# A change to a kernel

A Trainium2 kernel in raw Bass. Each change is traced through the code before it is run; then its result is given, and at the end why.

## The inputs

From the reference program:

~~~python
kernel_name = 'mk_vit_tower_cls_d1_tok_img768_r4_5011b3'
~~~

The reference program's inputs, by name, type and shape:

~~~text
x: float32 [32, 1, 96, 96]
cls_tok: float32 [1, 1, 192]
L0_tok_W: float32 [192, 256]
L0_attn_ln1_w: float32 [192]
L0_attn_ln1_b: float32 [192]
L0_attn_ln2_w: float32 [192]
L0_attn_ln2_b: float32 [192]
L0_attn_decay: float32 [192]
L0_attn_first: float32 [192]
L0_attn_Wk_a: float32 [192, 192]
L0_attn_Wv_a: float32 [192, 192]
L0_attn_Wr_a: float32 [192, 192]
L0_attn_Wo_a: float32 [192, 192]
L0_attn_Wk_f: float32 [768, 192]
L0_attn_Wv_f: float32 [192, 768]
L0_attn_Wr_f: float32 [192, 192]
L0_ffn_router_w: float32 [16, 192]
L0_ffn_router_b: float32 [16]
L0_ffn_corr_bias: float32 [16]
L0_ffn_gWg: float32 [16, 192, 96]
L0_ffn_gbg: float32 [16, 96]
L0_ffn_gWu: float32 [16, 192, 96]
L0_ffn_gbu: float32 [16, 96]
L0_ffn_gWd: float32 [16, 96, 192]
L0_ffn_gbd: float32 [16, 192]
L0_ffn_sWg: float32 [192, 192]
L0_ffn_sbg: float32 [192]
L0_ffn_sWu: float32 [192, 192]
L0_ffn_sbu: float32 [192]
L0_ffn_sWd: float32 [192, 192]
L0_ffn_sbd: float32 [192]
~~~

## The kernel

This version passes the check below. Parts that the changes do not touch are left out, as marked.

~~~python
from contextlib import ExitStack
import concourse.bass as bass
from concourse import mybir
F32, F32R = mybir.dt.float32, mybir.dt.float32r
ALU, ACT = mybir.AluOpType, mybir.ActivationFunctionType
AXX = mybir.AxisListType.X
BATCH, SIDE, PATCH, C = 32, 6, 16, 192
T = SIDE * SIDE + 1
PIX = PATCH * PATCH
HID = 4 * C
UPS = HID // 128
EXPERTS, INNER, EGROUPS, TOPG, TOPK = 16, 96, 4, 2, 4
EPG = EXPERTS // EGROUPS
ECH = EXPERTS * INNER // 128
SCH = 2
UNITS = SCH + ECH
# ... lines 17 to 23 stand in the diff
CROW = HALF
CPAD = CROW + EXPERTS + 1
# ... lines 26 to 31 left out
        self.tiles = -(-self.n // 128)
        self.tp = -(-self.n // self.tiles // 2) * 2
# ... lines 34 to 36 left out
        self.rounds = len(self.banks)
# ... lines 38 to 40 left out
GROUP = [Group(0, 6), Group(6, 10), Group(16, 10), Group(26, 6)]
LAST = len(GROUP) - 1
N = max(g.n for g in GROUP)
TP = max(g.tp for g in GROUP)
TILES = max(g.tiles for g in GROUP)
WK = N + N // 2
# ... lines 47 to 53 stand in the diff
    yield ("router", 128, 2, EXPERTS, True)
    yield ("sgu", 128, 2, 2 * C, True)
    yield from ((f"egu{i}", 128, 2, 512, True) for i in range(ECH // 2))
WHOLE = [("tok", 128, 2), ("o", 128, 2), ("down", 128, UPS), ("sd", 128, SCH), ("ed", 128, ECH)]
PIECES = list(_pieces())
PIECE_AT = {p[0]: n for n, p in enumerate(PIECES)}
RING, RING_COLS = 4, 2 * 512
PERIODS = ECH // 3
# ... lines 62 to 68 stand in the diff
    with ctx:
        def sb(name, shape, dt=F32):
            return ctx.enter_context(nc.sbuf_tensor(name, shape, dt))
        def pb(name, shape):
            return ctx.enter_context(nc.psum_tensor(name, shape, F32))
        def sem(name):
            return ctx.enter_context(nc.semaphore(name))
        per_group = {}
        def counted(name, n):
            s = sem(name)
            per_group[s] = n
            return s
        def at(s, g, n):
            return g * per_group[s] + n
# ... lines 83 to 87 left out
        def since(engine, s, g):
            if g:
# ... lines 90 to 95 stand in the diff
        gates = sb("gates", [128, ECH, N])
# ... lines 97 to 109 left out
        before = router_rows[:, 2 * EXPERTS:].rearrange("p (i j) -> p i j", j=EGROUPS)
        dec = sb("dec", [128, WK + 1])
        nothing, spare_v = sb("nothing", [128, len(PIECES)]), sb("spare_v", [128, 4 * len(GROUP)])
        minus_half = sb("minus_half", [TP, 2, TILES])
        minus_ident = sb("minus_ident", [128, 128], F32R)
        still = sb("still", [128, 256])
        pat = sb("pat", [128, 2, N])
# ... lines 117 to 149 left out
        act, hid, hid_s = sb("act", [128, 2, N]), sb("hid", [128, 2, N]), sb("hid_s", [128, N])
        relu, mix_hid = sb("relu", [128, N]), sb("mix_hid", [128, 2, N])
        sc, sfc = (sb(n, [TP, TILES, EXPERTS]) for n in ("sc", "sfc"))
        kept, left = (sb(n, [TP, TILES, SLOTS]) for n in ("kept", "left"))
# ... lines 154 to 156 left out
        top8, wanted = (sb(n, [TP, TILES, 8]) for n in ("top8", "wanted"))
# ... lines 158 to 160 left out
        PQ = pb("PQ", [128, 512])
# ... lines 162 to 170 left out
        def front_banks(g):
            return [PX, PX] if shared_bank(g) else [(PG if g else PF)[:, k, :] for k in range(2)]
# ... lines 173 to 176 left out
        raw_in = [sem(f"raw_in{i}") for i in range(RING)]
        hi_done, lo_done = sem("hi_done"), sem("lo_done")
        pe_low, act_low = sem("pe_low"), sem("act_low")
        consts_in = sem("consts_in")
        consts_done, pool_set = sem("consts_done"), sem("pool_set")
        setup_v = sem("setup_v")
        whole_in = {name: sem(f"in_{name}") for name, _, _ in WHOLE}
        var_ready, pool_rstd, rstd_ready, norm_ready, pe_transposed, act_high, act_full, stack_ready = (
            [None, *(counted(f"{n}{i}", k[i - 1] if isinstance(k, tuple) else k) for i in (1, 2, 3))] for n, k in (
# ... lines 186 to 191 stand in the diff
        pe_kvr = counted("pe_kvr", 5)
# ... lines 193 to 195 left out
        exp_out = counted("exp_out", 6)
        top_ready, pe_sub, sub_done = sem("top_ready"), sem("pe_sub"), sem("sub_done")
# ... lines 198 to 200 left out
        x1_ready = counted("x1_ready", 1)
        front_step = [sem(f"front_step{g}") for g in range(len(GROUP))]
# ... lines 203 to 206 left out
        act_square = counted("act_square", UPS)
        pe_mix = counted("pe_mix", UPS)
# ... lines 209 to 212 left out
        mid_step = [sem(f"mid_step{g}") for g in range(len(GROUP))]
# ... lines 214 to 216 left out
        gates_in = [sem(f"gates_in{j}") for j in range(PERIODS)]
        pe_gate = counted("pe_gate", UNITS)
        pe_value = counted("pe_value", UNITS - 1)
        act_silu = counted("act_silu", UNITS)
        mul_done = counted("mul_done", UNITS)
        hid_ready = counted("hid_ready", ECH)
        pe_down = counted("pe_down", UNITS)
        out_ready = counted("out_ready", 1)
        out_stored = [sem(f"out_stored{g}") for g in range(len(GROUP))]
# ... lines 226 to 244 left out
        def _(sp):
            def piece(n):
                name, prt, slots, cols, _ = PIECES[n]
                if n >= RING:
                    split(sp, n - RING + 1)
                sp.dma_start(raw[n % RING][0:prt, 0:slots * cols],
# ... lines 251 to 256 stand in the diff
            def gates_across(g):
                n = GROUP[g].n
                sp.wait_ge(act_cT, at(act_cT, g, 1))
                sp.dma_start(A["c_rows"][g, :, 0:n], hid_s[CROW:CROW + EXPERTS, 0:n]).then_inc(c_out, 16)
                sp.wait_ge(c_out, at(c_out, g, 16))
                if g == 0:
                    split(sp, len(PIECES))
                for j in range(PERIODS):
                    if g:
                        sp.wait_ge(hid_ready, at(hid_ready, g - 1, 3 * (j + 1)))
                    for chunk, a, b, e in SPANS:
                        expert = 4 * j + e
                        sp.dma_start(gates[a:b, 3 * j + chunk, 0:n],
                                     A["c_rows"][g, expert:expert + 1, 0:n].broadcast_to([b - a, n])).then_inc(gates_in[j], 16)
            def store(g):
                G = GROUP[g]
                sp.wait_ge(out_ready, at(out_ready, g, 1))
                for t in range(G.tiles):
# ... lines 275 to 297 stand in the diff
            patches(3)
# ... lines 299 to 305 left out
            for g in range(len(GROUP)):
# ... lines 307 to 313 stand in the diff
                pool.wait_ge(pool_set, n + 1)
            def root(n, g, cols):
                G = GROUP[g]
                pool.wait_ge(var_ready[n], at(var_ready[n], g, 2 if n == 1 else 1))
                nc.gpsimd.tensor_tensor(small[n]["rstd"][0:G.tp, 0:cols, 0:G.tiles], small[n]["var"][0:G.tp, 0:cols, 0:G.tiles],
                                        minus_half[0:G.tp, 0:cols, 0:G.tiles], ALU.pow).then_inc(pool_rstd[n], 1)
# ... lines 320 to 333 left out
        def act_norm_rows(act_e, g, n, x, col=0):
            G = GROUP[g]
            since(act_e, pe_transposed[n], g)
            for t in range(G.tiles):
                last = nc.scalar.activation(norm[n][0:G.tp, t, :], x[0:G.tp, t, :], ACT.Identity,
                                            bias=small[n]["shift"][0:G.tp, col, t:t + 1], scale=small[n]["rstd"][0:G.tp, col, t:t + 1])
            last.then_inc(norm_ready[n], 1)
        def act_stack(act_e, g, n, k, P):
# ... lines 342 to 347 stand in the diff
                                         scale=ln_w[part, n - 1, k:k + 1]).then_inc(done, 1)
            else:
                nc.scalar.activation(stack(n, g)[part, k, 0:G.n], P[k][part, 0:G.n], ACT.Copy).then_inc(act_high[n], 1)
# ... lines 351 to 363 stand in the diff
            for k in range(2):
                act_stack(act_e, g, 1, k, P)
                yield f"tr1{'ab'[k]}"
            if g == 0:
                act_e.wait_ge(consts_done, 1)
            tail = G.blocks[1]
            def tails(dst, low, high):
# ... lines 371 to 378 stand in the diff
            tails(K, lower, lower)
            yield "kt"
# ... lines 381 to 387 left out
            act_e.wait_ge(pe_kvr, at(pe_kvr, g, 3))
            nc.scalar.activation(V[:, 0:G.n], P[0][:, 0:G.n], ACT.Copy).then_inc(act_kvr, 1)
            yield "v"
            act_e.wait_ge(pe_kvr, at(pe_kvr, g, 4))
            tails(R, lower, upper)
            yield "rt"
            act_e.wait_ge(pe_kvr, at(pe_kvr, g, 5))
            nc.scalar.activation(R[:, 0:G.n], P[0][:, 0:G.n], ACT.Copy).then_inc(act_kvr, 1)
            yield "r"
            act_e.wait_ge(exp_in, at(exp_in, g, 1))
            nc.scalar.activation(new_sums(0, G.wk), new_sums(0, G.wk), ACT.Exp).then_inc(exp_out, 1)
# ... lines 399 to 403 left out
            last.then_inc(exp_out, 1)
            yield "expe"
            for i, a in enumerate(exponents(G)):
# ... lines 407 to 412 left out
                nc.scalar.activation(a, src, ACT.Exp).then_inc(exp_out, 1)
                yield f"w{i}"
            act_e.wait_ge(act_kvr, at(act_kvr, g, 6))
            nc.scalar.activation(R[:, 0:G.wk], R[:, 0:G.wk], ACT.Exp, scale=-1.0).then_inc(exp_out, 1)
            yield "wr"
        def act_first_rows(act_e, g):
# ... lines 419 to 424 left out
            last.then_inc(act_x0, 1)
# ... lines 426 to 428 left out
        def act_mid(act_e, g):
# ... lines 430 to 442 left out
            for m in range(UPS):
# ... lines 444 to 446 left out
                else:
                    act_e.wait_ge(act_square, at(act_square, g, m))
                nc.scalar.activation(relu[:, 0:G.n], PQ[:, 0:G.n], ACT.Relu).then_inc(act_relu, 1)
                act_e.wait_ge(act_relu, at(act_relu, g, m + 1))
                if m >= 2:
                    act_e.wait_ge(pe_mix, at(pe_mix, g, m - 1))
                elif m == 0:
                    since(act_e, pe_mix, g)
                nc.scalar.activation(mix_hid[:, m % 2, 0:G.n], relu[:, 0:G.n], ACT.Square).then_inc(act_square, 1)
                yield f"mix{m}"
# ... lines 457 to 464 stand in the diff
            act_e.wait_ge(logits_ready, at(logits_ready, g, 1))
# ... lines 466 to 469 left out
        def act_experts(act_e, g):
            G = GROUP[g]
            for n in range(UNITS):
# ... lines 473 to 479 left out
                nc.scalar.activation(act[128 - gate:128, n % 2, 0:G.n], PG[0:gate, gate_bank(n), 0:G.n], ACT.Silu, bias=bias).then_inc(act_silu, 1)
                yield f"e{n}"
        def act_gates(act_e, g):
            G = GROUP[g]
            act_e.wait_ge(pe_cT, at(pe_cT, g, 1))
            if g == 0:
                act_e.wait_ge(pool_set, CONSTANTS)
            else:
                act_e.wait_ge(pe_down, at(pe_down, g - 1, 2))
                act_e.wait_ge(c_out, at(c_out, g - 1, 16))
            nc.scalar.activation(hid_s[CROW:CPAD, 0:G.n], PQ[CROW:CPAD, 0:G.n], ACT.Copy).then_inc(act_cT, 1)
            yield "cT"
        @block.scalar
        def _(act_e):
            act_e.dma_start(columns[:, :], A["columns"]).then_inc(consts_in, 16)
            act_e.dma_start(router_rows[:, :], A["router_rows"].broadcast_to([TP, 2 * EXPERTS + EGROUPS * EGROUPS])).then_inc(consts_in, 16)
            tracks = tracks_of(act_e, act_high_parts, F=act_front, Z=act_first_rows, M=act_mid, Y=act_experts, C=act_gates)
            advance({**tracks, "L": act_low_parts(act_e)}, ACT_ORDER)
        V_ = nc.vector
        def dve_low_parts(v):
            for n, (name, prt, slots, cols, has_lo) in enumerate(PIECES[:FIRST_EGU]):
# ... lines 501 to 507 stand in the diff
                    V_.memset(nothing[:, n:n + 1], 0.0).then_inc(lo_done, 1)
# ... lines 509 to 512 left out
        def stepper(v, sem, spare):
            count, spares = [0], [0]
            def step(ins):
                count[0] += 1
                ins.then_inc(sem, 1)
            def settle():
                v.wait_ge(sem, count[0])
# ... lines 520 to 526 left out
            return step, settle, do, settle_apart
        def moments(v, steps, g, n, x):
# ... lines 529 to 540 stand in the diff
            for t in range(G.tiles):
                step(V_.bn_aggr(mv[0:G.tp, t, :], stats[0:G.tp, t, :]))
# ... lines 543 to 545 left out
            if n == 1:
                V_.tensor_scalar(var[0:G.tp, 1, 0:G.tiles], mean_sq, 1.0 + EPS, EPS * EPS, ALU.mult, ALU.add).then_inc(var_ready[n], 1)
            V_.tensor_scalar(var[0:G.tp, 0, 0:G.tiles], mean_sq, EPS, None, ALU.add).then_inc(var_ready[n], 1)
            yield f"var{n}"
        def shift_rows(v, g, n, cols):
            G = GROUP[g]
            v.wait_ge(pool_rstd[n], at(pool_rstd[n], g, 1))
            V_.scalar_tensor_tensor(small[n]["shift"][0:G.tp, 0:cols, 0:G.tiles],
                                    small[n]["mv"][0:G.tp, None, 0:G.tiles, 0].broadcast_to([G.tp, cols, G.tiles]), -1.0,
                                    small[n]["rstd"][0:G.tp, 0:cols, 0:G.tiles], ALU.mult, ALU.mult).then_inc(rstd_ready[n], 1)
        def split_low(v, g, n, src):
# ... lines 557 to 565 stand in the diff
                                 ALU.subtract).then_inc(stack_ready[n], 1)
                yield f"tr{n}{'ab'[k]}"
        def dve_front(v, g):
            G, wk = GROUP[g], GROUP[g].wk
            steps = stepper(v, front_step[g], spare_v[:, g:g + 1])
            step, settle, do, settle_apart = steps
# ... lines 572 to 584 left out
            V_.tensor_tensor(new_sums(0, wk), K[:, None, 0:wk].broadcast_to([128, 2, wk]), news, ALU.subtract).then_inc(exp_in, 1)
# ... lines 586 to 599 stand in the diff
            v.wait_ge(act_kf, at(act_kf, g, 1))
            last = V_.tensor_tensor(top[:, 0:wk], mx[:, OWN:OWN + wk], top[:, 0:wk], ALU.max)
            if g < BY_PE:
                last.then_inc(top_ready, 1)
                yield "top1"
            else:
                step(last)
                yield "top1"
                settle()
# ... lines 609 to 629 stand in the diff
            step(V_.tensor_tensor(mx[:, OWN_V:OWN_V + wk], V[:, 0:wk], mx[:, OWN:OWN + wk], ALU.mult))
# ... lines 631 to 634 left out
            yield "sum"
# ... lines 636 to 660 stand in the diff
            rs = (slice(0, G.tp), slice(0, G.tiles))
            V_.tensor_tensor(base[g % 2][rs], h0[g % 2][rs], x1[rs], ALU.add).then_inc(x1_ready, 1)
# ... lines 663 to 665 left out
        def dve_mid(v, g):
# ... lines 667 to 670 left out
            step, settle, do, settle_apart = steps
            v.wait_ge(x1_ready, at(x1_ready, g, 1))
            yield from moments(v, steps, g, 2, x1)
# ... lines 674 to 681 stand in the diff
            for bank, a, b in G.banks:
                step(V_.scalar_tensor_tensor(gate_r[0:tp, a:b, :], gate_r[0:tp, a:b, :], 1.0, rows(PF, G, bank, a, b), ALU.add, ALU.mult))
# ... lines 684 to 694 left out
            parts = PQ[0:tp, 0:tiles * 2 * EXPERTS].rearrange("p (t h e) -> p t h e", h=2, e=EXPERTS)
# ... lines 696 to 698 left out
            V_.tensor_tensor(sc[rs], sc[rs], parts[:, :, 1, :], ALU.add).then_inc(logits_ready, 1)
# ... lines 700 to 733 left out
            if g == 0:
                v.wait_ge(pool_set, CONSTANTS)
# ... lines 736 to 760 left out
            yield "guard"
# ... lines 762 to 769 stand in the diff
        def dve_gated(v, g):
# ... lines 771 to 787 stand in the diff
                yield f"s{n}"
        def dve_weighed(v, g):
            G = GROUP[g]
            for n in range(SCH, UNITS):
                v.wait_ge(mul_done, at(mul_done, g, n + 1))
                v.wait_ge(gates_in[(n - SCH) // 3], 16 * len(SPANS) * (g + 1))
                out = hid[:, n % 2, 0:G.n]
                V_.tensor_tensor(out, out, gates[:, n - SCH, 0:G.n], ALU.mult).then_inc(hid_ready, 1)
                yield f"x{n}"
            v.wait_ge(pe_down, at(pe_down, g, UNITS))
# ... lines 798 to 803 left out
        def _(v):
# ... lines 805 to 809 left out
            v.wait_ge(consts_in, 16 * 2)
# ... lines 811 to 817 left out
            nc.vector.memset(dec[:, 0:WK + 1:T], NEG).then_inc(consts_done, 1)
            v.wait_ge(setup_v, count[0])
            v.wait_ge(consts_done, 1)
            v.wait_ge(pool_set, CONSTANTS)
            advance(tracks_of(v, dve_low_parts, F=dve_front, M=dve_mid, S=dve_gated, X=dve_weighed), DVE_ORDER)
        mm = nc.tensor.matmul
        def need(pe, name):
            split(pe, PIECE_AT[name] + 1)
# ... lines 826 to 842 left out
        def down(G, P, src, w, start, stop):
            for t in range(G.tiles):
# ... lines 845 to 858 stand in the diff
            return last
        def pe_low_parts(pe):
            pe.wait_ge(consts_done, 1)
            for i, (name, _, slots, cols, _) in enumerate(PIECES[FIRST_EGU:]):
                n = FIRST_EGU + i
                for s in range(slots):
# ... lines 865 to 869 left out
                    mm(PA[:, s, 0:cols], minus_ident[:, :], hi[name][:, s, :], start=False, stop=True).then_inc(pe_low, 1)
                    yield f"{name}{'ab'[s]}"
        def pe_heat(pe):
            def spin():
                mm(PQ[:, 0:256], still[:, 0:128], still[:, :], start=True, stop=True, skip_group_check=True)
            pe.wait_ge(pool_set, 1)
# ... lines 876 to 878 left out
            pe.wait_ge(tok_out, 1)
            spin()
            yield "tok"
            pe.wait_ge(front_step[0], 1)
            spin()
            yield "stats0"
            pe.wait_ge(front_step[0], 2)
            spin()
            yield "stats1"
            pe.wait_ge(front_step[0], 4)
# ... lines 889 to 896 left out
            pe.wait_ge(front_step[0], 5)
# ... lines 898 to 901 left out
            pe.wait_ge(front_step[0], 6)
# ... lines 903 to 910 left out
            spin()
# ... lines 912 to 920 stand in the diff
                elif g >= 3:
# ... lines 922 to 931 stand in the diff
                transposed(pe, G, g, 1, k, P[k])
# ... lines 933 to 939 stand in the diff
            yield "k"
            if shared:
# ... lines 942 to 963 stand in the diff
                    for s in (slice(0, min(G.wk, 512)), slice(512, G.wk))[:1 + g]:
                        out = sub_bank(g, i)[:, s]
                        mm(out, ident32, a[:, s], start=True, stop=False, skip_group_check=True)
# ... lines 967 to 974 stand in the diff
                elif 1 <= g < LAST:
# ... lines 976 to 978 left out
                pe_rows(pe, G, o_banks(g)[bank], a, b, [(Zm, whole["o"][:, 0, :]), (Zt[G.n], whole["o"][:, 1, :])]).then_inc(pe_o, 3 - G.rounds)
# ... lines 980 to 1007 stand in the diff
                if m:
# ... lines 1009 to 1013 left out
                transposed(pe, G, g, 3, k, PF[:, k, :])
# ... lines 1015 to 1021 stand in the diff
                mm(out, x[0], router[:, 0, :], start=(t == 0), stop=False, skip_group_check=True)
                mm(out, x[1], router[:, 1, :], start=False, stop=False, skip_group_check=True)
                last = mm(out[:, 0:EXPERTS], x[2], router[:, 0, 0:EXPERTS], start=False, stop=True, skip_group_check=True)
            last.then_inc(pe_router, 1)
# ... lines 1026 to 1033 stand in the diff
                if n < SCH:
# ... lines 1035 to 1043 stand in the diff
                    continue
                pe.wait_ge(mul_done, at(mul_done, g, n))
                from_stack(G, PG[:, 1, 0:G.n], stack3[g % 2], name, slice(first_col + 128, first_col + 256)).then_inc(pe_value, 1)
                yield f"v{n}"
        def pe_downs(pe, g):
# ... lines 1049 to 1055 left out
                pe.wait_ge(out_ready, at(out_ready, g, 0))
            else:
# ... lines 1058 to 1072 stand in the diff
        @block.tensor
        def _(pe):
            tracks = tracks_of(pe, pe_low_parts, F=pe_front, M=pe_mid, G=pe_units, D=pe_downs)
            advance({**tracks, "H": pe_heat(pe)}, PE_ORDER)
COLUMNS = (("ln_w", 4), ("ln_b", 4), ("decay", 2), ("first", 2), ("egb", ECH), ("eub", ECH), ("sgb", SCH), ("sub", SCH), ("ident", 128))
def _order(*parts):
# ... lines 1079 to 1085 stand in the diff
    "M0:up5 W:egu3b M0:mix4 M0:mix5 F2:tr1a W:egu4a W:egu4b F2:tr1b W:egu5a W:egu5b M0:tr3 F1:o0 M0:logits F1:o1 G0:g0",
    "G0:g1 F2:k G0:v1 G0:g2 F2:kt G0:v2 G0:g3 F2:v D0:cT G0:v3 G0:g4 F2:rt D0:d1 M1:tr2 F2:r G0:v4 G0:g5 D0:d0 M1:rf M1:up0",
# ... lines 1088 to 1096 left out
    "G2:v10 D2:d9 G2:g11 G2:v11 D2:d10 G2:g12 G2:v12 D2:d11 G2:g13 G2:v13 D3:cT D2:d12 G3:g0 D2:d13 G3:g1 G3:v1 G3:g2 G3:v2",
    "G3:g3 D3:d1 G3:v3 G3:g4 D3:d0 G3:v4 D3:d2 G3:g5 D3:d3 G3:v5 G3:g6 D3:d4 G3:v6 G3:g7 D3:d5 G3:v7 G3:g8 D3:d6 G3:v8",
# ... lines 1099 to 1105 stand in the diff
    "M0:mix4 F1:wr M0:mix5 F2:ln1 L:egu3b F2:tr1a L:egu4a L:egu4b F2:tr1b M0:ln3 M0:tr3 L:egu5a M0:logits Y0:e0 Y0:e1",
    "L:egu5b F2:k Y0:e2 F2:kt F2:vt F2:kf Y0:e3 F2:v C0:cT M1:ln2 F2:rt Y0:e4 M1:tr2 Y0:e5 F2:r F2:exps M1:rf M1:mix0",
# ... lines 1108 to 1111 left out
    "Y1:e13 C2:cT M3:rf M3:mix0 M3:mix1 Y2:e0 Y2:e1 M3:mix2 M3:mix3 Y2:e2 Y2:e3 Y2:e4 Y2:e5 M3:mix4 Y2:e6 M3:mix5 Y2:e7",
    "Y2:e8 M3:ln3 M3:tr3 Y2:e9 Y2:e10 M3:logits Y2:e11 Y2:e12 Y2:e13 C3:cT Y3:e0 Y3:e1 Y3:e2 Y3:e3 Y3:e4 Y3:e5 Y3:e6 Y3:e7",
# ... lines 1114 to 1120 stand in the diff
    "F1:ab01 F1:ab10 F1:ab11 F2:aggr1 F1:weigh0 F1:weigh1 F1:own F2:var1 F1:sum F1:sum2 F2:ln1 F1:den F1:recip0 M0:gated",
    "M0:h1 M0:stats3 M0:aggr3 M0:var3 F1:recip1 M0:ln3 F1:z F2:tr1a F2:tr1b M0:tr3a M0:tr3b F1:x10 M0:high M0:logits",
# ... lines 1123 to 1151 left out
def kernel(**inputs):
# ... lines 1153 to 1155 left out
    I = {k: np.asarray(v) for k, v in inputs.items()}
    a = {}
    x = I["x"].reshape(BATCH, SIDE, PATCH, SIDE, PATCH).transpose(2, 4, 0, 1, 3)
    pat = np.zeros((PIX, BATCH, T), np.float32)
    pat[..., 1:] = x.reshape(PIX, BATCH, SIDE * SIDE)
# ... lines 1161 to 1169 stand in the diff
    for n in "wb":
        col["ln_" + n] = np.concatenate([_by_channel(I[f"L0_attn_ln{i}_{n}"]) for i in (1, 2)], axis=1)
# ... lines 1172 to 1174 left out
    for name, n, at in (("sgb", "sbg", 0), ("sub", "sbu", 128 - HALF)):
# ... lines 1176 to 1185 left out
    up = _stack(I["L0_attn_Wk_f"])
# ... lines 1187 to 1192 left out
    sd = np.zeros((128, SCH, C), np.float32)
    down = I["L0_ffn_sWd"].reshape(SCH * INNER, C)
# ... lines 1195 to 1206 left out
    A = {k: nc.dram_tensor(f"in_{k}", arrays[f"in_{k}"].shape, F32, kind="ExternalInput").ap() for k in a}
    A["out"] = nc.dram_tensor("out", (BATCH * T, C), F32, kind="ExternalOutput").ap()
    A["c_rows"] = nc.dram_tensor("c_rows", (len(GROUP), EXPERTS, N), F32, kind="Internal").ap()
# ... lines 1210 to 1212 left out
~~~

## The check

Each version is built for the chip and then run in the instruction-level simulator with its race detector on. The run must end, and the outputs must be finite and agree with the reference within bounds. A version can fail by a data race, a semaphore race, a deadlock, NaN or inf, wrong values, a read of memory that it has not written, or a refusal by the build. The simulator fills memory that was never written with NaN and refuses most reads of bytes that still belong to an earlier tile. The race detector takes semaphore waits and drains, with what follows from them, as order. Queue order serves between TensorE's matmuls and transposes, except in the row-tile case below; on another engine it does not order a compute instruction's write after an earlier compute instruction's read, whatever the distance. It also counts as data races, when nothing orders them, two engines on one PSUM bank and 32-partition quadrant, reads included; two matmuls from different row tiles of one tiling mode into one bank and quadrant; and two Pool instructions in which different Q7 cores both read or both write the same 16 partitions, the cores being counted from each operand's start partition. A wait on an engine's compute instruction covers its earlier compute instructions. Most reads of SBUF or PSUM bytes last written under another tensor's name are refused, padding included.

## Change 1, to the kernel above

~~~diff
--- before.py
+++ after.py
@@ -17,7 +17,7 @@
 SCALE = 2.5
 EPS = 1e-5
 NEG = -1e38
-CLS = 33
+CLS = 65
 PAD, TAKEN = -1e30, -2e30
 SLOTS = EXPERTS + 8 - TOPK
 HALF = SCH * INNER - 128
@@ -47,7 +47,6 @@
 WS = WK + 1
 def _pieces():
     yield ("cls", CLS, 1, C, False)
-    yield ("mask", CLS, 1, N, False)
     yield from ((m, 128, 2, cols, True) for m, cols in (("k", 256), ("v", 128), ("r", 256)))
     yield ("rf", 128, 2, C, True)
     yield from ((f"up{i}", 128, 2, HID // 2, True) for i in range(2))
@@ -62,7 +61,7 @@
 FIRST_EGU = PIECE_AT["egu0"]
 SPANS = ((0, 0, 96, 0), (0, 96, 128, 1), (1, 0, 64, 1), (1, 64, 128, 2), (2, 0, 32, 2), (2, 32, 128, 3))
 DOWNS = [1, 0, *range(2, UNITS)]
-CONSTANTS = 10
+CONSTANTS = 13
 BY_PE = 2
 def build(nc, A):
     ctx = ExitStack()
@@ -90,6 +89,7 @@
                 engine.wait_ge(s, at(s, g, 0))
         hi = {p[0]: sb(f"hi_{p[0]}", [p[1], p[2], p[3]], F32R) for p in PIECES if p[0] != "router"}
         lo = {p[0]: sb(f"lo_{p[0]}", [p[1], p[2], p[3]], F32R) for p in PIECES if p[4] and p[0] != "router"}
+        mask = sb("mask", [CLS, N], F32R)
         router = sb("router", [128, 2, 2 * EXPERTS], F32R)
         hi["router"], lo["router"] = router[:, :, 0:EXPERTS], router[:, :, EXPERTS:]
         whole = {name: sb(f"w_{name}", [p, n, C]) for name, p, n in WHOLE}
@@ -186,6 +186,7 @@
                 ("var_ready", (2, 1, 1)), ("pool_rstd", 1), ("rstd_ready", 1), ("norm_ready", 1), ("pe_transposed", 2),
                 ("act_high", 2), ("act_full", 2), ("stack_ready", 2)))
         pat_in = counted("pat_in", 16)
+        pat_first = sem("pat_first")
         pe_tok = counted("pe_tok", 2)
         tok_out = counted("tok_out", 2)
         act_x0 = counted("act_x0", 1)
@@ -251,6 +252,9 @@
                              A[f"w_{name}"]).then_inc(raw_in[n % RING], 16)
             def unsplit(name):
                 sp.dma_start(whole[name][:, :, :], A[f"w_{name}"]).then_inc(whole_in[name], 16)
+            def first_half(k):
+                sp.dma_start(pat[:, k, 0:GROUP[0].n], A["patches0"][:, k, :]).then_inc(pat_in if k else pat_first, 16)
+                sp.dma_start(whole["tok"][:, k, :], A["w_tok"][:, k, :]).then_inc(whole_in["tok"] if k else pat_first, 16)
             def patches(g):
                 since(sp, pe_tok, g)
                 sp.dma_start(pat[:, :, 0:GROUP[g].n], A[f"patches{g}"]).then_inc(pat_in, 16)
@@ -275,23 +279,23 @@
                     row = G.first * T + G.ts[t]
                     sp.dma_start(A["out"][row + G.skip(t):row + G.tp, :],
                                  h1[g % 2][G.skip(t):G.tp, t, :]).then_inc(out_stored[g], 16)
-            patches(0)
-            unsplit("tok")
-            for n in range(5):
+            for k in range(2):
+                first_half(k)
+            for n in range(4):
                 piece(n)
             unsplit("o")
-            piece(5)
+            piece(4)
             patches(1)
-            for n in range(6, 8):
+            for n in range(5, 7):
                 piece(n)
             unsplit("down")
-            for n in range(8, 10):
+            for n in range(7, 9):
                 piece(n)
             unsplit("sd")
-            for n in range(10, 13):
+            for n in range(9, 12):
                 piece(n)
             unsplit("ed")
-            for n in range(13, len(PIECES)):
+            for n in range(12, len(PIECES)):
                 piece(n)
             patches(2)
             gates_across(0)
@@ -307,7 +311,7 @@
                 sp.wait_ge(out_stored[g], 16 * GROUP[g].tiles)
         @block.gpsimd
         def _(pool):
-            constants = [(still[:, :], 1.0), (minus_half[:, :, :], -0.5), (hid_s[CROW:128, :], 1.0), (kept[:, :, EXPERTS:SLOTS], PAD), (wanted[:, :, TOPK:8], PAD),
+            constants = [(still[:, :], 1.0), (mask[:, :].bitcast(F32), 0.0), (mask[0:1, ::T].bitcast(F32), 1.0), (mask[CLS - 1:CLS, ::T].bitcast(F32), 1.0), (minus_half[:, :, :], -0.5), (hid_s[CROW:128, :], 1.0), (kept[:, :, EXPERTS:SLOTS], PAD), (wanted[:, :, TOPK:8], PAD),
                          (c_pad[:, :, 0:CPAD - 1], 0.0), (c_pad[:, :, CPAD - 1:CPAD], 1.0), (mx[:, 0:OWN], 0.0), *((z[:, :], 0.0) for z in Zt.values())]
             for n, (out, value) in enumerate(constants):
                 nc.gpsimd.memset(out, value).then_inc(pool_set, 1)
@@ -342,6 +346,8 @@
             G = GROUP[g]
             part = slice(64 * k, 128)
             act_e.wait_ge(pe_transposed[n], at(pe_transposed[n], g, k + 1))
+            if n == 3 and k == 0 and g >= 2:
+                act_e.wait_ge(pe_value, at(pe_value, g - 2, UNITS - 1))
             if n < 3:
                 for dst, done in ((stack(n, g), act_high[n]), (full[n], act_full[n])):
                     nc.scalar.activation(dst[part, k, 0:G.n], P[k][part, 0:G.n], ACT.Identity, bias=ln_b[part, n - 1, k:k + 1],
@@ -351,13 +357,17 @@
         def act_front(act_e, g):
             G, P = GROUP[g], front_banks(g)
             for bank, a, b in G.banks:
-                act_e.wait_ge(pe_tok, at(pe_tok, g, bank + 1))
+                if g == 0:
+                    act_e.wait_ge(front_step[0], G.tiles)
+                else:
+                    act_e.wait_ge(pe_tok, at(pe_tok, g, bank + 1))
                 if g >= 2 and bank == 0:
                     act_e.wait_ge(x1_ready, at(x1_ready, g - 2, 1))
                 nc.scalar.activation(h0[g % 2][0:G.tp, a:b, :], rows_of(P[bank], G, a, b), ACT.Copy).then_inc(tok_out, 3 - G.rounds)
                 yield f"tok{bank}"
             act_e.wait_ge(rstd_ready[1], at(rstd_ready[1], g, 1))
             if g == 0:
+                act_e.wait_ge(tok_out, at(tok_out, g, 2))
                 act_e.wait_ge(consts_in, 16 * 2)
             act_norm_rows(act_e, g, 1, h0[g % 2], 1)
             yield "ln1"
@@ -371,8 +381,8 @@
                 nc.scalar.activation(dst[0:64, tail], P[1][low, 0:G.half], ACT.Copy)
                 nc.scalar.activation(dst[64:128, tail], P[1][high, G.half:G.n], ACT.Copy).then_inc(act_kvr, 1)
             lower, upper = slice(0, 64), slice(64, 128)
+            act_e.wait_ge(pe_kvr, at(pe_kvr, g, 1))
             since(act_e, z_ready, g)
-            act_e.wait_ge(pe_kvr, at(pe_kvr, g, 1))
             nc.scalar.activation(K[:, 0:G.n], P[0][:, 0:G.n], ACT.Copy).then_inc(act_kvr, 1)
             yield "k"
             act_e.wait_ge(pe_kvr, at(pe_kvr, g, 2))
@@ -457,8 +467,6 @@
             act_e.wait_ge(rstd_ready[3], at(rstd_ready[3], g, 1))
             act_norm_rows(act_e, g, 3, h1[g % 2])
             yield "ln3"
-            if g >= 2:
-                act_e.wait_ge(pe_value, at(pe_value, g - 2, UNITS - 1))
             for k in range(2):
                 act_stack(act_e, g, 3, k, banks)
             yield "tr3"
@@ -501,7 +509,7 @@
                 src = raw[n % RING][0:prt, 0:slots * cols].rearrange("p (s c) -> p s c", s=slots)
                 v.wait_ge(hi_done, n + 1)
                 if name == "cls":
-                    low = slice(32, CLS)
+                    low = slice(CLS - 1, CLS)
                     V_.tensor_tensor(hi[name][low, :, :], src[low], hi[name][low, :, :].bitcast(F32),
                                      ALU.subtract).then_inc(lo_done, 1)
                 elif not has_lo:
@@ -529,12 +537,17 @@
             G = GROUP[g]
             step, settle, do, settle_apart = steps
             stats, mv, var = (small[n][k] for k in ("stats", "mv", "var"))
-            if n == 1:
-                since(v, act_x0, g)
-                since(v, norm_ready[1], g)
             for t in range(G.tiles):
-                if n == 1:
+                if n == 1 and g == 0:
+                    if t == 0:
+                        v.wait_ge(pe_tok, at(pe_tok, g, 2))
+                    step(V_.bn_stats(stats[0:G.tp, t, :], front_banks(g)[0][0:G.tp, t * C:(t + 1) * C]))
+                    continue
+                if n == 1 and t % 2 == 0:
                     v.wait_ge(tok_out, at(tok_out, g, 2 if G.rounds == 1 else 1 + t // 2))
+                if n == 1 and t == 0:
+                    since(v, act_x0, g)
+                    since(v, norm_ready[1], g)
                 step(V_.bn_stats(stats[0:G.tp, t, :], x[0:G.tp, t, :]))
             yield f"stats{n}"
             settle_apart()
@@ -557,9 +570,9 @@
             G = GROUP[g]
             out = stack(n, g)
             for k in range(2):
-                v.wait_ge(act_high[n], at(act_high[n], g, k + 1))
                 if n < 3:
                     v.wait_ge(act_full[n], at(act_full[n], g, k + 1))
+                v.wait_ge(act_high[n], at(act_high[n], g, k + 1))
                 part = slice(64 * k, 128)
                 low = out[:, 2, 0:G.n] if k == 0 else out[0:64, 1, 0:G.n]
                 V_.tensor_tensor(low, src[part, k, 0:G.n], out[part, k, 0:G.n].bitcast(F32),
@@ -586,14 +599,14 @@
             yield "sb"
             step(V_.tensor_tensor(view(E1, 0, WK, 2, wk), olds, news, ALU.subtract))
             yield "e1"
+            settle()
             v.wait_ge(exp_in, at(exp_in, g, 1))
-            settle()
             step(V_.memset(view(mx, 0, WK + 2 + T - 1, 2, wk)[:, :, ::T], NEG))
             V_.memset(edge_e1(wk), NEG).then_inc(exp_in, 1)
             yield "edge"
+            settle()
             if 1 <= g <= BY_PE:
                 v.wait_ge(pe_sub, 3 * g)
-            settle()
             step(V_.tensor_tensor(top[:, 0:wk], old_max(0, wk), old_max(1, wk), ALU.max))
             yield "top0"
             settle()
@@ -609,21 +622,22 @@
                 for i, a in enumerate(exponents(G)):
                     V_.tensor_tensor(a, a, top[:, 0:wk], ALU.subtract).then_inc(sub_done, 1)
                     yield f"sub{i}"
+            v.wait_ge(exp_out, at(exp_out, g, 1))
             v.wait_ge(act_kvr, at(act_kvr, g, 4))
-            v.wait_ge(exp_out, at(exp_out, g, 1))
             v2 = V[:, None, 0:wk].broadcast_to([128, 2, wk])
             step(V_.tensor_tensor(new_sums(1, wk), new_sums(0, wk), v2, ALU.mult))
             yield "sa"
-            settle()
             v.wait_ge(exp_out, at(exp_out, g, 2))
+            settle()
             for d in range(2):
                 for a in range(2):
                     x = new_sum(d, a, wk)
                     step(V_.tensor_tensor_scan(run(x, d), run(E1[:, d * WK:d * WK + wk], d), run(x, d), 0.0, ALU.mult, ALU.add))
                     yield f"ab{d}{a}"
-            settle()
             for d in range(2):
                 v.wait_ge(exp_out, at(exp_out, g, 3 + d))
+                if d == 0:
+                    settle()
                 step(V_.tensor_tensor(old_sums(d, wk), old_sums(d, wk), old_max(d, wk)[:, None, :].broadcast_to([128, 2, wk]), ALU.mult))
                 yield f"weigh{d}"
             v.wait_ge(exp_out, at(exp_out, g, 5))
@@ -636,25 +650,26 @@
             settle()
             step(V_.tensor_tensor(sums, sums, view(mx, OWN, WK, 2, wk), ALU.add))
             yield "sum2"
+            settle()
             v.wait_ge(exp_out, at(exp_out, g, 6))
-            settle()
             step(V_.scalar_tensor_tensor(K[:, 0:wk], R[:, 0:wk], 1.0, E1[:, 0:wk], ALU.add, ALU.mult))
             yield "den"
             settle()
             for h, s in enumerate(G.blocks):
                 step(V_.reciprocal(K[:, s], K[:, s]))
                 yield f"recip{h}"
+            settle()
             since(v, pe_o, g)
-            settle()
             V_.tensor_tensor(Zm[:, 0:G.n], K[:, G.blocks[0]], E1[:, WK:WK + G.n], ALU.mult)
             tail = slice(WK + G.n, WK + wk)
             zt = Zt[G.n]
             V_.tensor_tensor(zt[0:64, 0:G.half], K[0:64, G.blocks[1]], E1[0:64, tail], ALU.mult)
             V_.tensor_tensor(zt[64:128, G.half:G.n], K[64:128, G.blocks[1]], E1[64:128, tail], ALU.mult).then_inc(z_ready, 1)
             yield "z"
-            v.wait_ge(act_x0, at(act_x0, g, 1))
             for bank, a, b in G.banks:
                 v.wait_ge(pe_o, at(pe_o, g, bank + 1))
+                if bank == 0:
+                    v.wait_ge(act_x0, at(act_x0, g, 1))
                 V_.tensor_tensor(x1[0:G.tp, a:b, :], x1[0:G.tp, a:b, :], rows_of(o_banks(g)[bank], G, a, b), ALU.add).then_inc(x1_out, 3 - G.rounds)
                 yield f"x1{bank}"
             v.wait_ge(x1_out, at(x1_out, g, 2))
@@ -674,8 +689,8 @@
             shift_rows(v, g, 2, 1)
             yield "ln2"
             yield from split_low(v, g, 2, full[2])
+            v.wait_ge(pe_mix, at(pe_mix, g, UPS))
             v.wait_ge(act_rf, at(act_rf, g, 1))
-            v.wait_ge(pe_mix, at(pe_mix, g, UPS))
             if g >= 2:
                 v.wait_ge(out_stored[g - 2], 16 * GROUP[g - 2].tiles)
             h = h1[g % 2]
@@ -762,8 +777,8 @@
             settle()
             step(V_.reciprocal(cnt[rs], cnt[rs]))
             yield "share"
+            settle()
             since(v, pe_cT, g)
-            settle()
             V_.scalar_tensor_tensor(c_pad[0:tp, 0:tiles, CROW:CROW + EXPERTS], sc[rs], SCALE,
                                     cnt[0:tp, 0:tiles, None].broadcast_to(E3), ALU.mult, ALU.mult).then_inc(c_ready, 1)
             yield "routed"
@@ -771,17 +786,15 @@
             G = GROUP[g]
             for n in range(UNITS):
                 i, part = n % 2, slice(HALF if n == 0 else 0, 128)
+                if n:
+                    v.wait_ge(pe_value, at(pe_value, g, n))
+                v.wait_ge(act_silu, at(act_silu, g, n + 1))
                 if n < 2:
                     since(v, pe_down, g)
                 elif n == 2:
                     since(v, hid_ready, g)
-                elif n == 3:
-                    v.wait_ge(pe_down, at(pe_down, g, 1))
                 else:
-                    v.wait_ge(pe_down, at(pe_down, g, n - 1))
-                v.wait_ge(act_silu, at(act_silu, g, n + 1))
-                if n:
-                    v.wait_ge(pe_value, at(pe_value, g, n))
+                    v.wait_ge(pe_down, at(pe_down, g, 1 if n == 3 else n - 1))
                 bias = sub_[part, n:n + 1] if n < SCH else eub[:, n - SCH:n - SCH + 1]
                 out = hid_s[0:HALF, 0:G.n] if n == 0 else hid[:, i, 0:G.n]
                 V_.scalar_tensor_tensor(out, PG[part, 1, 0:G.n], bias, act[part, i, 0:G.n], ALU.add, ALU.mult).then_inc(mul_done, 1)
@@ -845,14 +858,28 @@
                 last = mm(tile_out(P, G, t), src[:, G.ts[t]:G.ts[t] + G.tp], w, start=start and t != 1, stop=stop, skip_group_check=True)
             return last
         def transposed(pe, G, g, n, k, bank):
-            pe.wait_ge(norm_ready[n], at(norm_ready[n], g, 1))
+            if k == 0:
+                pe.wait_ge(norm_ready[n], at(norm_ready[n], g, 1))
+            if n == 1 and k == 0:
+                pe.wait_ge(tok_out, at(tok_out, g, 2))
+                if g == 0:
+                    pe.wait_ge(consts_in, 16 * 2)
+            if n == 2 and k == 0:
+                pe.wait_ge(x1_ready, at(x1_ready, g, 1))
+                since(pe, stack_ready[3], g)
             for t in range(G.tiles):
                 last = nc.tensor.transpose(bank[:, G.ts[t]:G.ts[t] + G.tp], norm[n][0:G.tp, t, 64 * k:64 * k + 128], ident32[0:G.tp, 0:G.tp])
             last.then_inc(pe_transposed[n], 1)
-        def pe_rows(pe, G, bank, a, b, parts, last_piece=None):
+        def pe_rows(pe, G, bank, a, b, parts, arriving=False):
             for i, (src, w) in enumerate(parts):
-                if last_piece and i == len(parts) - 1:
-                    need(pe, last_piece)
+                if arriving and i == 0:
+                    pe.wait_ge(pat_first, 16 * 2)
+                elif arriving and i == 1:
+                    pe.wait_ge(whole_in["tok"], 16)
+                    pe.wait_ge(pat_in, 16)
+                elif arriving:
+                    need(pe, "cls")
+                    pe.wait_ge(pool_set, 4)
                 for t in range(a, b):
                     out = bank[0:G.tp, (t - a) * C:(t - a + 1) * C]
                     last = mm(out, src[:, G.ts[t]:G.ts[t] + G.tp], w, start=(i == 0 and t == a), stop=(i == len(parts) - 1), skip_group_check=True)
@@ -912,9 +939,9 @@
             yield "edge"
         def pe_front(pe, g):
             G, P, shared = GROUP[g], front_banks(g), shared_bank(g)
-            pe.wait_ge(whole_in["tok"], 16)
-            pe.wait_ge(pat_in, at(pat_in, g, 16))
-            parts = [(pat[:, 0, :], whole["tok"][:, 0, :]), (pat[:, 1, :], whole["tok"][:, 1, :]), (hi["mask"][:, 0, :], hi["cls"][:, 0, :])]
+            if g:
+                pe.wait_ge(pat_in, at(pat_in, g, 16))
+            parts = [(pat[:, 0, :], whole["tok"][:, 0, :]), (pat[:, 1, :], whole["tok"][:, 1, :]), (mask, hi["cls"][:, 0, :])]
             for bank, a, b in G.banks:
                 if shared and bank:
                     pe.wait_ge(tok_out, at(tok_out, g, bank))
@@ -922,10 +949,8 @@
                     pe.wait_ge(act_kvr, at(act_kvr, g - 1, 6))
                 elif g == 2:
                     pe.wait_ge(exp_out, at(exp_out, 0, 4))
-                pe_rows(pe, G, P[bank], a, b, parts, "mask").then_inc(pe_tok, 3 - G.rounds)
+                pe_rows(pe, G, P[bank], a, b, parts, g == 0).then_inc(pe_tok, 3 - G.rounds)
                 yield f"tok{bank}"
-            pe.wait_ge(consts_in, 16 * 2)
-            pe.wait_ge(tok_out, at(tok_out, g, 2))
             for k in range(2):
                 if shared and k:
                     pe.wait_ge(act_full[1], at(act_full[1], g, k))
@@ -933,7 +958,8 @@
                 yield f"tr1{'ab'[k]}"
             pe.wait_ge(stack_ready[1], at(stack_ready[1], g, 2))
             main, tails = slice(0, 128), slice(128, 256)
-            need(pe, "k")
+            if g == 0:
+                need(pe, "k")
             if shared:
                 pe.wait_ge(x1_out, at(x1_out, g - 1, 2))
             from_stack(G, P[0][:, 0:G.n], stack1, "k", main).then_inc(pe_kvr, 1)
@@ -942,22 +968,25 @@
                 pe.wait_ge(act_kvr, at(act_kvr, g, 1))
             from_stack(G, P[1][:, 0:G.n], stack1, "k", tails).then_inc(pe_kvr, 1)
             yield "kt"
-            need(pe, "v")
             pe.wait_ge(act_kvr, at(act_kvr, g, 3 if shared else 1))
+            if g == 0:
+                need(pe, "v")
             from_stack(G, P[0][:, 0:G.n], stack1, "v", main).then_inc(pe_kvr, 1)
             yield "v"
-            need(pe, "r")
             pe.wait_ge(act_kvr, at(act_kvr, g, 4 if shared else 3))
+            if g == 0:
+                need(pe, "r")
             from_stack(G, P[1][:, 0:G.n], stack1, "r", tails).then_inc(pe_kvr, 1)
             yield "rt"
             pe.wait_ge(act_kvr, at(act_kvr, g, 5 if shared else 4))
             from_stack(G, P[0][:, 0:G.n], stack1, "r", main).then_inc(pe_kvr, 1)
             yield "r"
             if g < BY_PE:
-                pe.wait_ge(consts_done, 1)
+                pe.wait_ge(top_ready, g + 1)
                 if g:
                     pe.wait_ge(act_kvr, at(act_kvr, g, 6))
-                pe.wait_ge(top_ready, g + 1)
+                else:
+                    pe.wait_ge(consts_done, 1)
                 for i, a in enumerate(exponents(G)):
                     if i > 1 - g:
                         pe.wait_ge(exp_out, at(exp_out, g, 2 + i + g - 1))
@@ -967,8 +996,9 @@
                         last = mm(out, minus_ident[:, :].bitcast(F32), top[:, s], start=False, stop=True, skip_group_check=True)
                     last.then_inc(pe_sub, 1)
                     yield f"sub{i}"
-            pe.wait_ge(whole_in["o"], 16)
             pe.wait_ge(z_ready, at(z_ready, g, 1))
+            if g == 0:
+                pe.wait_ge(whole_in["o"], 16)
             for bank, a, b in G.banks:
                 if g and bank:
                     pe.wait_ge(x1_out, at(x1_out, g, bank))
@@ -980,28 +1010,29 @@
                 yield f"o{bank}"
         def pe_mid(pe, g):
             G = GROUP[g]
-            pe.wait_ge(x1_ready, at(x1_ready, g, 1))
-            since(pe, stack_ready[3], g)
             for k in range(2):
                 transposed(pe, G, g, 2, k, PF[:, k, :])
             yield "tr2"
             pe.wait_ge(stack_ready[2], at(stack_ready[2], g, 2))
-            need(pe, "rf")
+            if g == 0:
+                need(pe, "rf")
             rows_from_stack(G, lambda t: tile_out(PF, G, t), (0, 2), stack2, "rf", slice(0, C)).then_inc(pe_rf, 1)
             yield "rf"
             def up(m):
-                need(pe, f"up{m // 3}")
                 if m == 0:
                     since(pe, act_cT, g)
                 else:
                     pe.wait_ge(act_relu, at(act_relu, g, m))
+                if g == 0 and m % 3 == 0:
+                    need(pe, f"up{m // 3}")
                 from_stack(G, PQ[:, 0:G.n], stack2, f"up{m // 3}", slice(m % 3 * 128, (m % 3 + 1) * 128)).then_inc(pe_up, 1)
             def mix(m):
+                pe.wait_ge(act_square, at(act_square, g, m + 1))
                 if m == 0:
                     pe.wait_ge(act_rf, at(act_rf, g, 1))
-                pe.wait_ge(act_square, at(act_square, g, m + 1))
+                    if g == 0:
+                        pe.wait_ge(whole_in["down"], 16)
                 down(G, PF, mix_hid[:, m % 2, :], whole["down"][:, m, :], m == 0, m == UPS - 1).then_inc(pe_mix, 1)
-            pe.wait_ge(whole_in["down"], 16)
             for m in range(UPS):
                 up(m)
                 yield f"up{m}"
@@ -1015,7 +1046,8 @@
             yield "tr3"
             pe.wait_ge(stack_ready[3], at(stack_ready[3], g, 2))
             pe.wait_ge(act_relu, at(act_relu, g, UPS))
-            need(pe, "router")
+            if g == 0:
+                need(pe, "router")
             for t in range(G.tiles):
                 x = [stack3[g % 2][:, p, G.ts[t]:G.ts[t] + G.tp] for p in range(3)]
                 out = PQ[0:G.tp, t * 2 * EXPERTS:(t + 1) * 2 * EXPERTS]
@@ -1026,8 +1058,8 @@
             yield "logits"
         def pe_units(pe, g):
             G = GROUP[g]
+            pe.wait_ge(stack_ready[3], at(stack_ready[3], g, 2))
             since(pe, mul_done, g)
-            pe.wait_ge(stack_ready[3], at(stack_ready[3], g, 2))
             if g == 0:
                 pe.wait_ge(exp_out, at(exp_out, 1, 6))
             for n in range(UNITS):
@@ -1035,9 +1067,10 @@
                     name, first_col = "sgu", 128 * n
                 else:
                     name, first_col = f"egu{(n - SCH) // 2}", (n - SCH) % 2 * 256
-                need(pe, name)
                 if n >= 2:
                     pe.wait_ge(act_silu, at(act_silu, g, n))
+                if g == 0 and first_col == 0:
+                    need(pe, name)
                 from_stack(G, PG[:, gate_bank(n), 0:G.n], stack3[g % 2], name, slice(first_col, first_col + 128)).then_inc(pe_gate, 1)
                 yield f"g{n}"
                 if n == 0:
@@ -1058,15 +1091,17 @@
                 split(pe, len(PIECES))
             for n in DOWNS:
                 if n < SCH:
-                    pe.wait_ge(whole_in["sd"], 16)
                     pe.wait_ge(mul_done, at(mul_done, g, n + 1))
+                    if g == 0 and n == DOWNS[0]:
+                        pe.wait_ge(whole_in["sd"], 16)
                     src, w = hid[:, n % 2, :], whole["sd"][:, n, :]
                     if n == 0:
                         pe.wait_ge(act_cT, at(act_cT, g, 1))
                         src, w = hid_s[0:CPAD, :], whole["sd"][0:CPAD, 0, :]
                 else:
-                    pe.wait_ge(whole_in["ed"], 16)
                     pe.wait_ge(hid_ready, at(hid_ready, g, n - SCH + 1))
+                    if g == 0 and n == SCH:
+                        pe.wait_ge(whole_in["ed"], 16)
                     src, w = hid[:, n % 2, :], whole["ed"][:, n - SCH, :]
                 down(G, PA, src, w, n == DOWNS[0], n == DOWNS[-1]).then_inc(pe_down, 1)
                 yield f"d{n}"
@@ -1079,7 +1114,7 @@
     return [tuple(e.split(":")) for part in parts for e in part.split()]
 POOL_ORDER = [(1, 0), (1, 1), (2, 0), (1, 2), (3, 0), (2, 1), (1, 3), (3, 1), (2, 2), (3, 2), (2, 3), (3, 3)]
 PE_ORDER = _order(
-    "H:early0 H:early1 H:early2 H:early3 F0:tok0 H:early4 H:early5 H:tok H:stats0 H:stats1 H:aggr H:var H:rstd F0:tr1a",
+    "H:early0 H:early1 H:early2 H:early3 H:early4 F0:tok0 H:early5 H:tok H:stats0 H:stats1 H:aggr H:var H:rstd F0:tr1a",
     "F0:tr1b F1:tok0 F1:tok1 F0:k F0:kt F0:v F0:rt F0:r H:scan0 H:scan1 H:sb0 H:sb1 H:e1 H:edge F0:sub0 F0:sub1 F0:sub2",
     "W:egu0a W:egu0b W:egu1a F1:tr1a F1:tr1b W:egu1b W:egu2a F0:o0 F1:k F1:kt F1:v W:egu2b F1:rt F1:r M0:tr2 F2:tok0",
     "W:egu3a F2:tok1 F1:sub0 M0:rf M0:up0 F1:sub1 M0:up1 M0:mix0 F1:sub2 M0:up2 M0:mix1 M0:up3 M0:mix2 M0:up4 M0:mix3",
@@ -1099,7 +1134,7 @@
     "G3:g9 D3:d7 G3:v9 G3:g10 D3:d8 G3:v10 G3:g11 D3:d9 G3:v11 G3:g12 D3:d10 G3:v12 G3:g13 D3:d11 G3:v13 D3:d12 D3:d13",
 )
 ACT_ORDER = _order(
-    "W:cls W:mask W:k W:v F0:tok0 W:r F0:ln1 Z0:x0 F0:tr1a F0:tr1b W:rf W:up0 W:up1 F0:k F0:kt F0:vt F0:kf F0:v F0:rt",
+    "W:cls W:k W:v F0:tok0 W:r F0:ln1 Z0:x0 F0:tr1a F0:tr1b W:rf W:up0 W:up1 F0:k F0:kt F0:vt F0:kf F0:v F0:rt",
     "W:router F1:tok0 F1:tok1 F0:r F0:exps F0:expe W:sgu W:egu0 F0:w0 F0:w1 F0:w2 W:egu1 W:egu2 L:egu0a F0:wr F1:ln1",
     "L:egu0b L:egu1a F1:tr1a F1:tr1b L:egu1b L:egu2a W:egu3 F1:k F1:kt F1:vt F1:kf F1:v M0:ln2 F1:rt Z1:x0 F1:r F1:exps",
     "F2:tok0 M0:tr2 F2:tok1 F1:expe F1:w0 L:egu2b M0:rf M0:mix0 W:egu4 F1:w1 M0:mix1 W:egu5 F1:w2 M0:mix2 L:egu3a M0:mix3",
@@ -1114,7 +1149,7 @@
     "Y3:e8 Y3:e9 Y3:e10 Y3:e11 Y3:e12 Y3:e13",
 )
 DVE_ORDER = _order(
-    "W:cls W:mask W:k F0:stats1 F0:aggr1 F0:var1 W:v F0:ln1 W:r F0:tr1a F0:tr1b W:rf W:up0 W:up1 F0:scan0 F0:scan1 F0:sb",
+    "W:cls W:k F0:stats1 F0:aggr1 F0:var1 W:v F0:ln1 W:r F0:tr1a F0:tr1b W:rf W:up0 W:up1 F0:scan0 F0:scan1 F0:sb",
     "F0:e1 F1:stats1 F0:edge W:router F0:top0 F0:top1 F0:sa F1:aggr1 F0:ab00 F0:ab01 F0:ab10 F0:ab11 F1:var1 F0:weigh0",
     "F0:weigh1 F0:own F0:sum F1:ln1 F0:sum2 W:sgu F0:den F0:recip0 F0:recip1 F0:z F1:tr1a F1:tr1b F0:x10 F0:x1 M0:stats2",
     "M0:aggr2 M0:var2 F1:scan0 M0:ln2 F1:scan1 F1:sb F1:e1 F1:edge F1:top0 F1:top1 F1:sa M0:tr2a M0:tr2b F2:stats1 F1:ab00",
@@ -1161,9 +1196,8 @@
     for i, g in enumerate(GROUP):
         a[f"patches{i}"] = pat[:, g.first:g.first + g.images].reshape(2, 128, g.n).transpose(1, 0, 2)
     cls = np.zeros((CLS, C), np.float32)
-    cls[0::32] = I["cls_tok"].reshape(1, C)
+    cls[0::CLS - 1] = I["cls_tok"].reshape(1, C)
     a["w_cls"] = cls
-    a["w_mask"] = ((np.arange(N) % T == 0) & (np.arange(CLS) % 32 == 0)[:, None]).astype(np.float32)
     before = np.where(np.arange(EGROUPS)[None, :] < np.arange(EGROUPS)[:, None], -np.finfo(np.float32).tiny, 0).astype(np.float32)
     a["router_rows"] = np.concatenate([I["L0_ffn_router_b"].reshape(-1), I["L0_ffn_corr_bias"].reshape(-1), before.reshape(-1)])[None]
     col = {"ident": np.eye(128, dtype=np.float32)}
~~~

### Trace

1. Hunks in order.
 - `CLS` goes 33→65, and the "mask" piece is dropped.
 - `CONSTANTS` goes 10→13, with new SBUF `mask` [65,N] F32R and new semaphore `pat_first`.
 - SP splits the first patches and tok loads into halves and renumbers its pieces.
 - Pool gains three memsets.
 - ACT: the stack3 wait moves into `act_stack`, `act_front` waits on `front_step[0]` and `tok_out`, and the K waits swap.
 - DVE: the cls low row becomes 64, bn_stats for g=0 reads PSUM, and many waits are reordered.
 - PE: waits move into `transposed` and `pe_rows`, `need` calls become g==0 only, and weight waits become first-use only.
 - Orders lose W:mask, and H:early4 moves ahead of F0:tok0.
 - Host arrays: cls rows 0 and 64 are set, and w_mask is gone.

2. Constants count. The list is still, three masks, minus_half, hid_s, kept, wanted, two c_pad, mx, and one per Zt value. Group sizes 6 and 10 give n=222 and 370, so two Zt tensors if keyed by size, as `Zt[G.n]` suggests. The old list gives 8+2=10, which agrees with the old constant; the new one gives 13. The three mask memsets overlap in partitions 0 and 64, but `pool.wait_ge(pool_set, n + 1)` follows each memset, so overwriting and different Q7 cores are both ordered. still is increment 1, the masks 2 to 4; PE's `pool.set` wait of 4 therefore covers all of `mask`, and the heat track's wait of 1 still means `still`.

3. Mask values. Zeros over [65,370], then ones at columns 0,37,...,333 of rows 0 and 64. Host cls is nonzero at `0::64`, rows 0 and 64. ACT writes the high part over all rows; DVE replaces row 64 with src−hi after `hi_done` 1. The product is hi+lo at class columns, the same as with row 32. K=65 contracts matching partitions 0..64 of `mask` and `hi["cls"]`. Partition 64 is a quadrant start, and both DVE inputs start there. All 65 rows are written under the name `mask` before use.

4. Is the F32R operand legal when Pool wrote it through `bitcast(F32)`? The element size is unchanged, and 0.0 and 1.0 need no rounding. The Trainium skill does not say that a producer must write F32R. No printed line shows such a refusal, so this stays a residual build risk only.

5. Pieces: cls0 k1 v2 r3 rf4 up0=5 up1=6 router7 sgu8 egu0..5=9..14. SP issues 0–3, o, 4, patches(1), 5–6, down, 7–8, sd, 9–11, ed, 12–14: every index once. Piece 4 waits for split 1 (cls), piece 5 for split 2. patches(1) waits `pe_tok` 2, which needs tok, both patch halves, cls and Pool; all precede it on SP. Nothing circular there.

6. `pat_first` gets two increments of 16 and one wait at 32, so both transfers must finish. `pat_in` and `whole_in["tok"]` each receive one 16 from half 1. Could patches(1) fill the `pat_in` 16 early? It is issued only after `pe_tok` 2, which follows PE's wait; group 1 waits 32. That is ordered.

7. Group 0 statistics. tiles=2, tp=112, and one round makes `pe_tok` +2. DVE waits `pe_tok` 2 at t=0, then reads columns 0–191 and 192–383 of `front_banks(0)[0]`, matching the `(t - a) * C` layout with a=0. One PSUM input is legal. ACT reads the same bank only after `front_step[0]` ≥ 2. The heat track's thresholds (stats0 at 1, stats1 at 2, aggr at 4) agree that the first two increments are these bn_stats. DVE and ACT reads are therefore serial. PE overwrites the bank at tr1a only after `tok_out` 2, which follows ACT, which follows DVE; its spins go to `PQ`.

8. Removed cover: DVE no longer waits `tok_out` for g=0, so does `rstd_ready` still order ACT's h0 read? The added `act_e.wait_ge(tok_out, at(tok_out, g, 2))` before `act_norm_rows` supplies it. DVE's later read of h0 for `base` follows `act_x0`, an ACT instruction issued after that wait, which covers it.

9. Cycle test. ACT runs W:cls W:k W:v, then F0:tok0, which needs DVE stats1. DVE runs W:cls, W:k, then stats1, needing hi_done 2 and `pe_tok`. PE's tok0 needs cls and `pool_set` 4; early4 in front is a heat step whose lines are partly left out, the printed wait being `pool_set` 1. H:tok follows tok0 on PE and waits for ACT. No loop closes.

10. Later groups' moments: G1 has 3 tiles, two rounds. t=0 waits 1, t=1 shares bank 0, t=2 waits 2. G3 has one round, and t=0 waits 2. The `since` waits sit at t=0 before the first write to stats, so the reuse order is kept.

11. `transposed`: k=1 follows k=0 on PE, so its waits carry over. n=1 keeps `tok_out` and constants; n=2 keeps `x1_ready` and `stack_ready[3]`. The stack3 wait in `act_stack` comes before its write at k=0, g≥2, and ACT's k=1 follows it.

12. First-use waits on PE. up needs at m=0 and 3; sgu at n=0 (first_col 0); egu at even n, covering the odd n. sd at DOWNS[0]=1 covers n=0; ed at n=2 covers the rest. down is waited for at mix0, o at the first o. The g=0 step precedes its g>0 counterpart in the printed PE order (F0:k before F1:k, M0:up0 before M1:up0), and a wait blocks everything later on that engine.

13. DVE reorderings. The settle before weigh0 remains, now after `exp_out` 3 at d=0; ab11 is still covered. sa, edge, den, z and routed only swap two adjacent waits. `act_x0` at bank 0 still precedes the x1 write. In `dve_gated`, n=3 waits `pe_down` 1, n=4 waits 3: unchanged values.

14. Correction to step 2: the semaphore is `pool_set`; the count stands. Weighing: no ordering or value fault follows from the printed lines. The riskiest new access is DVE's PSUM read of the tok bank, closed against ACT by `act_e.wait_ge(front_step[0], G.tiles)` and against PE by the `tok_out` wait. The remaining doubt is the builder's view of the F32R memset. The forecast is a pass.

Verdict before the run: it passes the check (chance of passing: 83 in 100).

### Result

The version passed the check. It also gave the right result on a Trainium2 chip.

## Why change 1 passed

A near version failed with a semaphore race:

~~~text
SemaphoreRace: PE (I-2021) waits for semaphore $112 in_tok >= 16, which can be met by SP (I-53) (incremented it to 16) and also by SP (I-55) (incremented it to 32): on hardware the wait may pass after either.
~~~

From that version to this one:

~~~diff
--- before.py
+++ after.py
@@ -255,5 +255,5 @@
             def first_half(k):
                 sp.dma_start(pat[:, k, 0:GROUP[0].n], A["patches0"][:, k, :]).then_inc(pat_in if k else pat_first, 16)
-                sp.dma_start(whole["tok"][:, k, :], A["w_tok"][:, k, :]).then_inc(whole_in["tok"], 16)
+                sp.dma_start(whole["tok"][:, k, :], A["w_tok"][:, k, :]).then_inc(whole_in["tok"] if k else pat_first, 16)
             def patches(g):
                 since(sp, pe_tok, g)
@@ -873,7 +873,9 @@
         def pe_rows(pe, G, bank, a, b, parts, arriving=False):
             for i, (src, w) in enumerate(parts):
-                if arriving and i < 2:
-                    pe.wait_ge(whole_in["tok"], 16 * (i + 1))
-                    pe.wait_ge(pat_in if i else pat_first, 16)
+                if arriving and i == 0:
+                    pe.wait_ge(pat_first, 16 * 2)
+                elif arriving and i == 1:
+                    pe.wait_ge(whole_in["tok"], 16)
+                    pe.wait_ge(pat_in, 16)
                 elif arriving:
                     need(pe, "cls")
~~~

The easiest place to break is the split load. `first_half` now starts four DMAs for k=0 and k=1 with no wait on SP between them, so they can be in flight together.

The rule comes from the message and from the Trainium skill on DMA: a wait that either of two increments can meet may pass after either, and increments of 16 from two DMAs in flight on one semaphore can mix, so a partial count does not say which data has landed.

In the near version both tok halves incremented `whole_in["tok"]`, and PE's first wait was `pe.wait_ge(whole_in["tok"], 16 * (i + 1))`, that is 16 at i=0. The message says that I-53 (to 16) and I-55 (to 32) can both meet it. These are the k=0 and k=1 tok loads, the only DMAs in the printed code that increment it.

Here `.then_inc(whole_in["tok"] if k else pat_first, 16)` puts both k=0 transfers on `pat_first`. PE waits for their full total with `pe.wait_ge(pat_first, 16 * 2)`. `whole_in["tok"]` gets a single 16 and is waited for at 16. `pat_in` gets one 16 for group 0; the next comes from `patches(1)`, which SP issues only after `since(sp, pe_tok, g)`, hence after PE's wait. Each printed PE wait on these three therefore has one meaning.

The trace in hindsight. The forecast was right. Step 6 decided it: "both transfers must finish" at 32, with one 16 each on `pat_in` and `whole_in["tok"]`; the near version instead put two 16s on `whole_in["tok"]` and waited at 16. The closing step ranked the PSUM read of the tok bank as riskiest; the near run points to the split load instead. Step 5's "all precede it on SP" does not hold for the Pool memsets, which run on Pool and not on SP; they wait for nothing from SP, so its conclusion stands. The slip "pool.set" in step 2 was put right in step 14. The pass settles step 4's doubt about the F32R `mask` written by Pool, and the chip run agrees. Step 9 rested partly on left-out heat lines, and step 10's two rounds for G1 on left-out `banks` lines.

To carry over. When one DMA is split into two that are in flight together, check that no wait uses a partial count of a semaphore both increment: either wait for the full total or give each part its own semaphore.
